# A change to a kernel

A Trainium2 kernel in raw Bass. Each change is traced through the code before it is run; then its result is given, and at the end why.

## The inputs

From the reference program:

~~~python
kernel_name = 'mk_adj_resnorm_d2_adj_r2_2051e1'
_drawn_inputs = setup_inputs
def setup_inputs(seed: int=0):
    np.random.seed(seed)
    _w = jnp.asarray
    def _rec_inputs():
        import jax
        import jax.numpy as jnp
        _gk = jax.random.key(seed)
        x = -0.000929 + 1 * jax.random.normal(jax.random.fold_in(_gk, 1), (8192, 64), jnp.float32)
        _a = jax.random.bernoulli(jax.random.fold_in(_gk, 2), 0.000976562, (8192, 8192))
        _a = jnp.logical_or(_a, jnp.swapaxes(_a, -1, -2))
        _a = jnp.logical_or(_a, jnp.eye(8192, dtype=bool))
        _af = _a.astype(jnp.float32)
        _af = _af * jax.random.uniform(jax.random.fold_in(_gk, 3), (8192, 8192), jnp.float32, 0.05, 0.0423436)
        adj = _af
        return (x, adj)
    x, adj = _rec_inputs()
    def _L0_gnn_setup():
        import jax, jax.numpy as jnp
        import numpy as np
        N, F_IN, F_OUT, K = (8192, 64, 64, 3)
        key = jax.random.key(seed)
        k1, k2, k3, k4 = jax.random.split(key, 4)
        x = jax.random.normal(k1, (N, F_IN), dtype=jnp.float32)
        L_tilde = jax.random.normal(k2, (N, N), dtype=jnp.float32) / np.float32(np.sqrt(N))
        stdv = 1.0 / np.sqrt(F_OUT)
        weights = jax.random.uniform(k3, (K + 1, F_IN, F_OUT), dtype=jnp.float32, minval=-stdv, maxval=stdv)
        bias = jax.random.uniform(k4, (F_OUT,), dtype=jnp.float32, minval=-stdv, maxval=stdv)
        return {'x': x, 'L_tilde': L_tilde, 'weights': weights, 'bias': bias}
    _L0_gnn_all = _L0_gnn_setup()
    _L0_gnn_in = {k: v for k, v in _L0_gnn_all.items() if k in ('weights', 'bias')}
    del _L0_gnn_all
    def _L1_gnn_setup():
        import jax, jax.numpy as jnp
        import numpy as np
        N = 5000
        DIM = 64
        F_CONST = 1.0
        B_CONST = 0.1
        R_CONST = 0.01
        key = jax.random.key(seed)
        k1, k2 = jax.random.split(key)
        t = jnp.zeros((1,), dtype=jnp.float32)
        x = jax.random.uniform(k1, (N, DIM), dtype=jnp.float32)
        A = jax.random.uniform(k2, (N, N), dtype=jnp.float32)
        return {'t': t, 'x': x, 'A': A}
    _L1_gnn_all = _L1_gnn_setup()
    _L1_gnn_in = {k: v for k, v in _L1_gnn_all.items() if k in ('t',)}
    del _L1_gnn_all
    return {'x': x, 'adj': adj, 'L0_gnn_weights': _L0_gnn_in['weights'], 'L0_gnn_bias': _L0_gnn_in['bias'], 'L1_gnn_t': _L1_gnn_in['t']}
def setup_inputs(seed=0):
    import zlib
    import numpy as np
    out = dict(_drawn_inputs(seed))
    spreads = {}
    factors = {}
    for name, (base, spread) in spreads.items():
        noise = np.random.default_rng([zlib.crc32(name.encode()), seed]).standard_normal(out[name].shape)
        drawn = base * np.exp(spread * noise) if base else spread * noise
        out[name] = jnp.asarray(drawn.astype(out[name].dtype))
    for name, factor in factors.items():
        out[name] = (out[name] * factor).astype(out[name].dtype)
    return out
~~~

## The kernel

This version passes the check below. Lines that stand in the diff are not repeated here, as marked.

~~~python
from contextlib import ExitStack
import concourse.bass as bass
from concourse import mybir
# ... lines 4 to 9 stand in the diff
CUT = 6
EPS = 1e-5
# ... lines 12 to 72 stand in the diff
        sq = sb("sq", [P, tiles, feat])
# ... lines 74 to 103 stand in the diff
                    sp.reg_alu(col_at, col_at, nb, op=ALU.mod)
# ... lines 105 to 121 stand in the diff
                    sp.reg_alu(col_at, col_at, 0, op=ALU.max)
                else:
# ... lines 124 to 186 stand in the diff
            nc.gpsimd.memset(turn_w[:], 0.0).then_inc(s_ident, 1)
            pool.wait_ge(s_ident, 1)
            nc.gpsimd.affine_select(out=turn_w[:, 0, feat:P], in_=turn_w[:, 0, feat:P],
                                    compare_op=ALU.not_equal, fill=1.0, base=0,
                                    pattern=[[-1, feat]], channel_multiplier=1).then_inc(s_ident, 1)
# ... lines 192 to 257 stand in the diff
                for t in range(tiles):
                    last = nc.tensor.matmul(turned[:, t, :], turn_in[:, t * P:(t + 1) * P],
# ... lines 260 to 298 stand in the diff
                dve.drain()
                nc.vector.tensor_tensor(src, src, mean.unsqueeze(2).broadcast_to([P, tiles, feat]),
                                        ALU.subtract)
                dve.drain()
                nc.vector.tensor_tensor(sq[:], src, src, ALU.mult)
                dve.drain()
# ... lines 305 to 386 stand in the diff
    from concourse.bass_utils import run_bass_kernel_spmd
    n, feat = x.shape
    wide = 512
    nb, tiles = n // wide, wide // P
    adj, x = np.asarray(adj), np.asarray(x)
    a_blocks = np.ascontiguousarray(
        adj.reshape(nb, wide, nb, tiles, P).transpose(0, 2, 4, 3, 1))
    x_rows = np.ascontiguousarray(x.reshape(nb, tiles, P, feat).transpose(2, 0, 1, 3))
    arrays = {"a_blocks": a_blocks, "x_rows": x_rows, "x_cols": np.ascontiguousarray(x.T),
              "weights": np.ascontiguousarray(L0_gnn_weights), "bias": np.ascontiguousarray(L0_gnn_bias)}
    nc = bacc.Bacc("TRN2", target_bir_lowering=False, num_devices=1)
    args = [nc.dram_tensor(k, v.shape, F32, kind="ExternalInput").ap() for k, v in arrays.items()]
    out = nc.dram_tensor("out", (nb, P, tiles, feat), F32, kind="ExternalOutput").ap()
    chebyshev_program(nc, *args, out)
    result = run_bass_kernel_spmd(nc, [arrays], core_ids=[0])
    got = result.results[0]["out"]
    return np.ascontiguousarray(got.transpose(0, 2, 1, 3).reshape(n, feat))
~~~

## The check

Each version is built for the chip and then run in the instruction-level simulator with its race detector on. The run must end, and the outputs must be finite and agree with the reference within bounds. A version can fail by a data race, a semaphore race, a deadlock, NaN or inf, wrong values, a read of memory that it has not written, or a refusal by the build. The simulator fills memory that was never written with NaN and refuses most reads of bytes that still belong to an earlier tile.

## Change 1, to the kernel above

~~~diff
--- before.py
+++ after.py
@@ -4,6 +4,7 @@
 P = 128
 ALU = mybir.AluOpType
 F32 = mybir.dt.float32
+F32R = mybir.dt.float32r
 ACT = mybir.ActivationFunctionType
 AX_X = mybir.AxisListType.X
 SLOTS = 4
@@ -12,61 +13,88 @@
 F_CONST, B_CONST, R_CONST = 1.0, 0.1, 0.01
 DOWN, UP2, DOWN3, LAST = range(4)
 NOW = (0, 1, 0, 1)
+DIAGONAL = (DOWN, DOWN3)
 class Row:
     def __init__(self, sweep, r, n, before):
         self.sweep, self.r, self.n, self.before = sweep, r, n, before
-        short = n if isinstance(n, int) else CUT
-        needed = short - 2 if sweep in (UP2, DOWN3) else short - 1
-        self.close_at = max(0, min(2, needed))
-        self.use_at = max(0, min(4, needed))
+        self.diagonal = sweep in DIAGONAL
+        latest = max(0, (n if isinstance(n, int) else CUT) - 1)
+        self.turn_at = min(2, latest)
+        self.use_at = min(4, latest)
 def rows(eng, nb):
-    yield Row(DOWN, 0, nb, None)
+    yield Row(DOWN, 0, nb - 1, None)
     with eng.Fori(1, nb) as r:
-        yield Row(DOWN, r, nb, (DOWN, r - 1))
+        yield Row(DOWN, r, nb - 1, (DOWN, r - 1))
     before = (DOWN, nb - 1)
-    for n in range(1, CUT):
-        yield Row(UP2, nb - n, n, before)
-        before = (UP2, nb - n)
-    with eng.Fori(CUT, nb + 1) as n:
-        yield Row(UP2, nb - n, n, (UP2, nb + 1 - n))
+    for n in range(CUT):
+        yield Row(UP2, nb - 1 - n, n, before)
+        before = (UP2, nb - 1 - n)
+    with eng.Fori(CUT, nb) as n:
+        yield Row(UP2, (nb - 1) - n, n, (UP2, nb - n))
     before = (UP2, 0)
-    for n in range(1, CUT):
-        yield Row(DOWN3, n - 1, n, before)
-        before = (DOWN3, n - 1)
-    with eng.Fori(CUT, nb + 1) as n:
-        yield Row(DOWN3, n - 1, n, (DOWN3, n - 2))
-    yield Row(LAST, 0, nb, (DOWN3, nb - 1))
-    with eng.Fori(1, nb - CUT + 1) as r:
-        yield Row(LAST, r, nb - r, (LAST, r - 1))
-    for n in range(CUT - 1, 0, -1):
-        yield Row(LAST, nb - n, n, (LAST, nb - n - 1))
-def blocks(eng, row, split):
-    if isinstance(row.n, int) and row.n <= split:
-        yield from range(row.n)
+    for n in range(CUT):
+        yield Row(DOWN3, n, n, before)
+        before = (DOWN3, n)
+    with eng.Fori(CUT, nb - 1) as n:
+        yield Row(DOWN3, n, n, (DOWN3, n - 1))
+    yield Row(DOWN3, nb - 1, nb - 1, (DOWN3, nb - 2))
+    yield Row(LAST, 0, nb - 1, (DOWN3, nb - 1))
+    with eng.Fori(1, nb - CUT) as r:
+        yield Row(LAST, r, (nb - 1) - r, (LAST, r - 1))
+    for n in range(CUT - 1, -1, -1):
+        yield Row(LAST, nb - 1 - n, n, (LAST, nb - 2 - n))
+def blocks(eng, row):
+    first = row.use_at + 1
+    if isinstance(row.n, int) and row.n <= first:
+        yield from range(max(1, row.n))
         return
-    yield from range(split)
-    with eng.Fori(split, row.n) as k:
+    yield from range(first)
+    with eng.Fori(first, row.n) as k:
         yield k
+def at(k, position):
+    return isinstance(k, int) and k == position
+def column(row, k, nb):
+    if row.sweep == DOWN:
+        return (row.r + 1 + k) % nb
+    if row.sweep == UP2:
+        return (nb - 1) - k
+    if row.sweep == DOWN3:
+        return k
+    return row.r + 1 + k
+class Count:
+    def __init__(self, eng, name, top, start=0):
+        self.eng, self.top = eng, top
+        self.reg = eng.alloc_register(name)
+        eng.reg_mov(self.reg, start)
+    def value(self):
+        return self.eng.snap(self.reg, min_val=0, max_val=self.top)
+    def add(self, by=1):
+        self.eng.reg_add(self.reg, self.reg, by)
 def chebyshev_program(nc: bass.Bass, a_blocks, x_rows, x_cols, weights, bias, out):
     nb, _, _, _, wide = a_blocks.shape
     tiles = wide // P
+    half = tiles // 2
     feat = x_cols.shape[0]
-    assert feat == 64 and wide == 512 and nb % SLOTS == 0
-    row_count = 4 * nb
+    off_diagonal = nb * (nb - 1)
+    assert feat == 64 and wide == 512 and (off_diagonal // 2) % SLOTS == 0
+    many = 4 * nb * nb * tiles
     with ExitStack() as ctx:
-        def sb(name, shape):
-            return ctx.enter_context(nc.sbuf_tensor(name, shape, F32))
+        def sb(name, shape, dtype=F32):
+            return ctx.enter_context(nc.sbuf_tensor(name, shape, dtype))
         def psum(name, shape):
             return ctx.enter_context(nc.psum_tensor(name, shape, F32))
         def sem(name):
             return ctx.enter_context(nc.semaphore(name))
         a_ring = sb("a_ring", [P, SLOTS, tiles * wide])
-        operand = sb("operand", [P, nb, tiles, 2, feat])
-        staged_op = sb("staged_op", [P, tiles, 2 * feat])
+        a_diag = sb("a_diag", [P, 2, tiles * wide])
+        a_high = sb("a_high", [P, 2, tiles * wide], F32R)
+        a_low = sb("a_low", [P, 2, tiles * wide], F32R)
+        operand = sb("operand", [P, nb, tiles, 2, 2, feat], F32R)
+        staged = sb("staged", [P, tiles, 2, 2 * feat], F32R)
         cols = sb("cols", [P, nb, wide])
         natural = sb("natural", [P, nb, tiles, feat])
         turn_in = sb("turn_in", [P, wide])
-        zero = sb("zero", [P, tiles, feat])
+        zero = sb("zero", [P, wide])
         bias_all = sb("bias_all", [P, feat])
         turn_w = sb("turn_w", [P, 3, P])
         h = sb("h", [P, tiles, feat])
@@ -74,30 +102,36 @@
         stat = sb("stat", [P, 2, tiles])
         acc = psum("acc", [P, 2, wide])
         turned = psum("turned", [P, tiles, P])
-        s_x = sem("s_x")
+        s_x = [sem(f"s_x{c}") for c in range(4)]
         s_const = sem("s_const")
         s_ident = sem("s_ident")
         s_opinit = sem("s_opinit")
         s_slot = [sem(f"s_slot{i}") for i in range(SLOTS)]
         s_landed = sem("s_landed")
-        s_staged = sem("s_staged")
+        s_diag = sem("s_diag")
+        s_high = sem("s_high")
+        s_low = sem("s_low")
+        s_high_d = sem("s_high_d")
+        s_low_d = sem("s_low_d")
+        s_staged_a = sem("s_staged_a")
+        s_staged_p = sem("s_staged_p")
         s_tile = sem("s_tile")
+        s_zeroed = sem("s_zeroed")
         s_turnin = sem("s_turnin")
         s_turned = sem("s_turned")
-        s_row = sem("s_row")
+        s_result = sem("s_result")
+        s_bank = sem("s_bank")
         s_var = sem("s_var")
         s_std = sem("s_std")
         s_out = sem("s_out")
         block = ctx.enter_context(nc.Block())
         @block.sync
         def _(sp):
-            quads = sp.alloc_register("quads")
-            former = sp.alloc_register("former")
-            row_at = sp.alloc_register("row_at")
-            col_at = sp.alloc_register("col_at")
-            edge = sp.alloc_register("edge")
-            for reg in (quads, former, row_at, col_at, edge):
-                sp.reg_mov(reg, 0)
+            quads = Count(sp, "quads", many)
+            former = Count(sp, "former", many)
+            row_at, col_at, edge = (sp.alloc_register(name) for name in ("row_at", "col_at", "edge"))
+            sp.reg_mov(row_at, 0)
+            sp.reg_mov(col_at, 1)
             def step(sweep):
                 if sweep == DOWN:
                     sp.reg_add(col_at, col_at, 1)
@@ -105,17 +139,19 @@
                     sp.reg_alu(edge, col_at, row_at, op=ALU.is_equal)
                     sp.reg_add(row_at, row_at, edge)
                     sp.reg_add(col_at, col_at, edge)
+                    sp.reg_add(col_at, col_at, edge)
                     sp.reg_alu(col_at, col_at, nb, op=ALU.mod)
                 elif sweep == UP2:
+                    sp.reg_alu(col_at, col_at, 1, op=ALU.subtract)
                     sp.reg_alu(edge, col_at, row_at, op=ALU.is_equal)
                     sp.reg_alu(row_at, row_at, edge, op=ALU.subtract)
+                    sp.reg_alu(row_at, row_at, 0, op=ALU.max)
                     sp.reg_alu(edge, edge, nb, op=ALU.mult)
-                    sp.reg_alu(col_at, col_at, 1, op=ALU.subtract)
                     sp.reg_alu(col_at, col_at, edge, op=ALU.max)
                     sp.reg_alu(col_at, col_at, nb - 1, op=ALU.min)
                 elif sweep == DOWN3:
+                    sp.reg_add(col_at, col_at, 1)
                     sp.reg_alu(edge, col_at, row_at, op=ALU.is_equal)
-                    sp.reg_add(col_at, col_at, 1)
                     sp.reg_add(row_at, row_at, edge)
                     sp.reg_alu(edge, edge, -nb, op=ALU.mult)
                     sp.reg_add(col_at, col_at, edge)
@@ -124,63 +160,142 @@
                     sp.reg_add(col_at, col_at, 1)
                     sp.reg_alu(edge, col_at, nb, op=ALU.is_equal)
                     sp.reg_add(row_at, row_at, edge)
+                    sp.reg_alu(col_at, col_at, nb, op=ALU.mod)
                     sp.reg_alu(edge, edge, row_at, op=ALU.mult)
-                    sp.reg_alu(col_at, col_at, nb, op=ALU.mod)
+                    sp.reg_add(col_at, col_at, edge)
+                    sp.reg_alu(edge, edge, 1, op=ALU.min)
                     sp.reg_add(col_at, col_at, edge)
             def quad(sweep, first=False):
-                q = sp.snap(quads, min_val=0, max_val=(nb * nb * 4) // SLOTS)
-                f = sp.snap(former, min_val=0, max_val=(nb * nb * 4) // SLOTS)
+                q, f = quads.value(), former.value()
                 for s in range(SLOTS):
                     if not first or s == SLOTS - 1:
                         oldest = (s + 1) % SLOTS
                         sp.wait_ge(s_slot[oldest], 16 * (q if oldest else q + 1))
                         sp.sem_inc(s_landed, 1)
                     if not first:
-                        sp.wait_ge(s_tile, f * (SLOTS * tiles) + (s + 1) * tiles)
+                        sp.wait_ge(s_low, f * (SLOTS * 2) + (s + 1) * 2)
                     r = sp.snap(row_at, min_val=0, max_val=nb - 1)
                     c = sp.snap(col_at, min_val=0, max_val=nb - 1)
                     sp.dma_start(a_ring[:, s, :],
                                  a_blocks[r, c].rearrange("p t i -> p (t i)")).then_inc(s_slot[s], 16)
                     step(sweep)
-                sp.reg_add(quads, quads, 1)
+                quads.add()
                 if not first:
-                    sp.reg_add(former, former, 1)
+                    former.add()
             quad(DOWN, first=True)
-            with sp.Fori(1, nb * nb // SLOTS) as _q:
+            with sp.Fori(1, off_diagonal // SLOTS) as _q:
                 quad(DOWN)
-            tri = nb * (nb + 1) // 2 // SLOTS
-            for sweep, start in ((UP2, (nb - 1, nb - 1)), (DOWN3, (0, 0)), (LAST, (0, 0))):
+            triangle = off_diagonal // 2 // SLOTS
+            for sweep, start in ((UP2, (nb - 2, nb - 1)), (DOWN3, (1, 0)), (LAST, (0, 1))):
                 sp.reg_mov(row_at, start[0])
                 sp.reg_mov(col_at, start[1])
-                with sp.Fori(0, tri) as _q:
+                with sp.Fori(0, triangle) as _q:
                     quad(sweep)
-            total = nb * nb // SLOTS + 3 * tri
             for s in range(1, SLOTS):
-                sp.wait_ge(s_slot[s], 16 * total)
+                sp.wait_ge(s_slot[s], 16 * (off_diagonal // SLOTS + 3 * triangle))
                 sp.sem_inc(s_landed, 1)
             sp.wait_ge(s_out, 16 * nb)
         @block.scalar
         def _(act):
+            def load_diagonal(r, place):
+                act.dma_start(a_diag[:, place, :], a_blocks[r, r].rearrange("p t i -> p (t i)")
+                              ).then_inc(s_diag, 16)
             for c in range(4):
                 part = slice(c * nb // 4, (c + 1) * nb // 4)
-                act.dma_start(natural[:, part], x_rows[:, part]).then_inc(s_x, 16)
+                act.dma_start(natural[:, part], x_rows[:, part]).then_inc(s_x[c], 16)
             act.dma_start(cols[feat:P], x_cols.rearrange("f (b i) -> f b i", i=wide)).then_inc(s_const, 16)
+            load_diagonal(0, 0)
+            act.dma_start(bias_all[:, :], bias.rearrange("(a f) -> a f", a=1).broadcast_to([P, feat])
+                          ).then_inc(s_const, 16)
             act.wait_ge(s_ident, 3)
             act.dma_start(turn_w[0:feat, 0, 0:feat], weights[1]).then_inc(s_const, 16)
             act.dma_start(turn_w[feat:P, 0, 0:feat], weights[0]).then_inc(s_const, 16)
             act.dma_start(turn_w[0:feat, 2, 0:feat], weights[3]).then_inc(s_const, 16)
             act.dma_start(turn_w[feat:P, 2, 0:feat], weights[2]).then_inc(s_const, 16)
-            act.dma_start(bias_all[:, :], bias.rearrange("(a f) -> a f", a=1).broadcast_to([P, feat])
-                          ).then_inc(s_const, 16)
-            def root(count):
-                act.wait_ge(s_var, count)
-                nc.scalar.activation(stat[:, 1, :], stat[:, 1, :], ACT.Sqrt).then_inc(s_std, 1)
-            with act.Fori(0, nb) as r:
-                root(r + 1)
-            with act.Fori(0, nb) as r:
-                root(r + (nb + 1))
-                act.wait_ge(s_row, r + (3 * nb + 1))
-                act.dma_start(out[r], natural[:, r]).then_inc(s_out, 16)
+            total = Count(act, "total", many)
+            ring = Count(act, "ring", many)
+            slot_no = Count(act, "slot_no", SLOTS - 1)
+            diag = Count(act, "diag", many)
+            loads = Count(act, "loads", many)
+            closed = Count(act, "closed", many)
+            norms = Count(act, "norms", many)
+            freed = Count(act, "freed", many)
+            tile_freed = Count(act, "tile_freed", many)
+            col_at = act.alloc_register("col_at")
+            handled = [0]
+            def round_block(source, ready, done):
+                high = a_high[:, total.value() % 2, :]
+                for g in range(2):
+                    if handled[0] >= 2:
+                        act.wait_ge(s_tile, freed.value() + (g + 1) * half)
+                    if g == 0:
+                        act.wait_ge(*ready())
+                    part = slice(g * half * wide, (g + 1) * half * wide)
+                    act.activation(high[:, part], source[:, part], ACT.Copy).then_inc(done, 1)
+                if handled[0] >= 2:
+                    freed.add(tiles)
+            def stage():
+                col = act.snap(col_at, min_val=0, max_val=nb - 1)
+                for t in range(half):
+                    if handled[0] >= 1:
+                        act.wait_ge(s_tile, tile_freed.value() + (t + 1))
+                    act.activation(staged[:, t].rearrange("p a f -> p (a f)"),
+                                   operand[:, col, t].rearrange("p a s f -> p (a s f)"), ACT.Copy
+                                   ).then_inc(s_staged_a, 1)
+                if handled[0] >= 1:
+                    tile_freed.add(tiles)
+                total.add()
+                handled[0] += 1
+            def diagonal_block(first):
+                if first:
+                    loads.add()
+                place = (loads.value() + 1) % 2
+                round_block(a_diag[:, place, :], lambda: (s_diag, 16 * loads.value()), s_high_d)
+                diag.add()
+            for row in rows(act, nb):
+                for k in blocks(act, row):
+                    if at(k, row.use_at) and row.before:
+                        sweep, before = row.before
+                        if sweep in (DOWN3, LAST):
+                            norms.add()
+                            act.wait_ge(s_var, norms.value())
+                            act.activation(stat[:, 1, :], stat[:, 1, :], ACT.Sqrt).then_inc(s_std, 1)
+                        if sweep in DIAGONAL:
+                            diagonal_block(first=False)
+                            act.reg_mov(col_at, before)
+                        closed.add()
+                        act.wait_ge(s_result, closed.value())
+                        if sweep in DIAGONAL:
+                            stage()
+                        if sweep == LAST:
+                            act.dma_start(out[before], natural[:, before]).then_inc(s_out, 16)
+                    if at(row.n, 0):
+                        break
+                    if handled[0] == 0:
+                        act.wait_ge(s_opinit, 1)
+                    slot = slot_no.value()
+                    round_block(a_ring[:, slot, :], lambda: (s_landed, ring.value() + 1), s_high)
+                    act.reg_mov(col_at, column(row, k, nb))
+                    stage()
+                    ring.add()
+                    slot_no.add()
+                    act.reg_alu(slot_no.reg, slot_no.reg, SLOTS, op=ALU.mod)
+                if row.diagonal:
+                    split_before = diag.value()
+                    diagonal_block(first=True)
+                    act.reg_mov(col_at, row.r)
+                    stage()
+                    if not (row.sweep == DOWN3 and at(row.r, nb - 1)):
+                        act.reg_mov(col_at, (row.r + 1) % nb)
+                        if row.before:
+                            act.wait_ge(s_low_d, split_before * 2)
+                        load_diagonal(act.snap(col_at, min_val=0, max_val=nb - 1), loads.value() % 2)
+            norms.add()
+            act.wait_ge(s_var, norms.value())
+            act.activation(stat[:, 1, :], stat[:, 1, :], ACT.Sqrt).then_inc(s_std, 1)
+            closed.add()
+            act.wait_ge(s_result, closed.value())
+            act.dma_start(out[nb - 1], natural[:, nb - 1]).then_inc(s_out, 16)
         @block.gpsimd
         def _(pool):
             nc.gpsimd.memset(zero[:], 0.0)
@@ -192,66 +307,69 @@
             nc.gpsimd.affine_select(out=turn_w[:, 1, feat:P], in_=turn_w[:, 1, feat:P],
                                     compare_op=ALU.not_equal, fill=1.0, base=-feat,
                                     pattern=[[-1, feat]], channel_multiplier=1).then_inc(s_ident, 1)
-            former = pool.alloc_register("former")
-            row_no = pool.alloc_register("row_no")
+            closed = Count(pool, "closed", many)
+            tile_freed = Count(pool, "tile_freed", many)
             col_at = pool.alloc_register("col_at")
-            pool.reg_mov(former, 0)
-            pool.reg_mov(row_no, 0)
+            handled = [0]
             pool.wait_ge(s_opinit, 1)
-            def stage(col, first):
-                f = pool.snap(former, min_val=0, max_val=nb * nb * 4 * tiles)
-                for t in range(tiles):
-                    if not first:
-                        pool.wait_ge(s_tile, f + (t + 1))
-                    nc.gpsimd.tensor_copy(staged_op[:, t, :],
-                                          operand[:, col, t].rearrange("p s f -> p (s f)")
-                                          ).then_inc(s_staged, 1)
-                if not first:
-                    pool.reg_add(former, former, tiles)
-            started = False
+            def wait_for_result():
+                pool.wait_ge(s_result, closed.value())
+            def stage():
+                col = pool.snap(col_at, min_val=0, max_val=nb - 1)
+                for t in range(half, tiles):
+                    if handled[0] >= 1:
+                        pool.wait_ge(s_tile, tile_freed.value() + (t + 1))
+                    nc.gpsimd.tensor_copy(staged[:, t].rearrange("p a f -> p (a f)"),
+                                          operand[:, col, t].rearrange("p a s f -> p (a s f)")
+                                          ).then_inc(s_staged_p, 1)
+                if handled[0] >= 1:
+                    tile_freed.add(tiles)
+                handled[0] += 1
             for row in rows(pool, nb):
-                number = pool.snap(row_no, min_val=0, max_val=row_count)
-                for k in blocks(pool, row, row.use_at + 1):
-                    if isinstance(k, int) and k == 0 and row.sweep in (UP2, DOWN3):
-                        pool.drain()
-                        nc.gpsimd.tensor_copy(operand[:, row.r, :, 1 - NOW[row.sweep], :], zero[:])
-                        pool.drain()
-                    if row.sweep == DOWN:
-                        col = (row.r + k) % nb
-                    elif row.sweep == UP2:
-                        col = (nb - 1) - k
-                    elif row.sweep == DOWN3:
-                        col = k
-                    else:
-                        col = row.r + k
-                    pool.reg_mov(col_at, col)
-                    col = pool.snap(col_at, min_val=0, max_val=nb - 1)
-                    if isinstance(k, int) and k == row.use_at and row.before:
-                        pool.wait_ge(s_row, number)
-                    stage(col, first=not started)
-                    started = True
-                pool.reg_add(row_no, row_no, 1)
+                for k in blocks(pool, row):
+                    if at(k, row.use_at) and row.before:
+                        sweep, before = row.before
+                        closed.add()
+                        if sweep in DIAGONAL:
+                            pool.reg_mov(col_at, before)
+                            wait_for_result()
+                            stage()
+                    if at(row.n, 0):
+                        break
+                    pool.reg_mov(col_at, column(row, k, nb))
+                    if at(k, row.use_at) and row.before and row.before[0] not in DIAGONAL:
+                        wait_for_result()
+                    stage()
+                if row.diagonal:
+                    pool.reg_mov(col_at, row.r)
+                    if at(row.n, 0) and row.before:
+                        wait_for_result()
+                    stage()
         @block.tensor
         def _(pe):
-            block_no = pe.alloc_register("block_no")
-            slot_no = pe.alloc_register("slot_no")
-            row_no = pe.alloc_register("row_no")
-            rows_off = pe.alloc_register("rows_off")
-            for reg in (block_no, slot_no, row_no, rows_off):
-                pe.reg_mov(reg, 0)
-            def multiply(bank, first):
-                b = pe.snap(block_no, min_val=0, max_val=nb * nb * 4)
-                slot = pe.snap(slot_no, min_val=0, max_val=SLOTS - 1)
-                pe.wait_ge(s_landed, b + 1)
+            total = Count(pe, "total", many)
+            ring = Count(pe, "ring", many)
+            diag = Count(pe, "diag", many)
+            row_no = Count(pe, "row_no", many)
+            banks = Count(pe, "banks", many, start=1)
+            def multiply(bank, start, on_diagonal=False):
+                x = total.value()
+                high, low = a_high[:, x % 2, :], a_low[:, x % 2, :]
+                count, split = (diag, s_low_d) if on_diagonal else (ring, s_low)
+                y = count.value()
                 for t in range(tiles):
-                    pe.wait_ge(s_staged, b * tiles + (t + 1))
-                    nc.tensor.matmul(acc[:, bank, :], staged_op[:, t, :],
-                                     a_ring[:, slot, t * wide:(t + 1) * wide],
-                                     start=first and t == 0, stop=False,
-                                     skip_group_check=True).then_inc(s_tile, 1)
-                pe.reg_add(block_no, block_no, 1)
-                pe.reg_add(slot_no, slot_no, 1)
-                pe.reg_alu(slot_no, slot_no, SLOTS, op=ALU.mod)
+                    if t % half == 0:
+                        pe.wait_ge(split, y * 2 + (t // half + 1))
+                    pe.wait_ge(s_staged_a if t < half else s_staged_p, x * half + (t % half + 1))
+                    part = slice(t * wide, (t + 1) * wide)
+                    nc.tensor.matmul(acc[:, bank, :], staged[:, t, 0, :], high[:, part],
+                                     start=start and t == 0, stop=False, skip_group_check=True)
+                    nc.tensor.matmul(acc[:, bank, :], staged[:, t, 0, :], low[:, part],
+                                     start=False, stop=False, skip_group_check=True)
+                    nc.tensor.matmul(acc[:, bank, :], staged[:, t, 1, :], high[:, part],
+                                     start=False, stop=False, skip_group_check=True).then_inc(s_tile, 1)
+                total.add()
+                count.add()
             def turn(sweep, number):
                 pe.wait_ge(s_turnin, number)
                 kind = {DOWN: 0, UP2: 1, DOWN3: 2, LAST: 1}[sweep]
@@ -260,39 +378,57 @@
                                             turn_w[:, kind, :], start=True, stop=True)
                 last.then_inc(s_turned, 1)
             for row in rows(pe, nb):
-                number = pe.snap(row_no, min_val=0, max_val=row_count)
-                bank = number % 2
+                number = row_no.value()
+                bank, bank_before = number % 2, (number + 1) % 2
                 if row.before:
-                    pe.wait_ge(s_row, pe.snap(rows_off, min_val=0, max_val=row_count))
-                    pe.reg_add(rows_off, rows_off, 1)
-                for k in blocks(pe, row, max(1, row.close_at + 1)):
-                    if isinstance(k, int) and k == row.close_at and row.before:
+                    pe.wait_ge(s_bank, banks.value())
+                    banks.add()
+                for k in blocks(pe, row):
+                    if at(k, row.turn_at) and row.before:
                         turn(row.before[0], number)
-                    multiply(bank, isinstance(k, int) and k == 0)
-                pe.reg_add(row_no, row_no, 1)
-            turn(LAST, row_count)
+                    if at(k, row.use_at) and row.before and row.before[0] in DIAGONAL:
+                        multiply(bank_before, False, on_diagonal=True)
+                    if at(row.n, 0):
+                        break
+                    multiply(bank, at(k, 0))
+                if row.diagonal:
+                    multiply(bank, at(row.n, 0), on_diagonal=True)
+                elif at(row.n, 0):
+                    nc.tensor.matmul(acc[:, bank, :], zero[:, 0:P], zero[:, :], start=True, stop=False,
+                                     skip_group_check=True).then_inc(s_zeroed, 1)
+                row_no.add()
+            turn(LAST, 4 * nb)
         @block.vector
         def _(dve):
-            dve.wait_ge(s_x, 64)
-            nc.vector.memset(operand[:, :, :, 1, :], 0.0)
-            nc.vector.tensor_copy(operand[:, :, :, 0, :], natural[:]).then_inc(s_opinit, 1)
-            nc.vector.memset(turn_in[:], 0.0)
-            dve.drain()
-            dve.wait_ge(s_const, 6 * 16)
-            dve.wait_ge(s_ident, 3)
-            block_no = dve.alloc_register("block_no")
-            row_no = dve.alloc_register("row_no")
-            norm_no = dve.alloc_register("norm_no")
-            length = dve.alloc_register("length")
-            count = dve.alloc_register("count")
-            dve.reg_mov(norm_no, 0)
-            dve.reg_mov(block_no, 0)
-            dve.drain()
-            dve.reg_mov(row_no, 0)
+            nc.vector.memset(operand[:, :, :, :, 1, :].bitcast(F32), 0.0)
+            for c in range(4):
+                part = slice(c * nb // 4, (c + 1) * nb // 4)
+                dve.wait_ge(s_x[c], 16)
+                nc.vector.tensor_copy(operand[:, part, :, 0, 0, :], natural[:, part])
+                dve.drain()
+                last = nc.vector.tensor_tensor(operand[:, part, :, 1, 0, :], natural[:, part],
+                                               operand[:, part, :, 0, 0, :], ALU.subtract)
+            last.then_inc(s_opinit, 1)
+            dve.sem_inc(s_bank, 1)
+            total = Count(dve, "total", many)
+            ring = Count(dve, "ring", many)
+            slot_no = Count(dve, "slot_no", SLOTS - 1)
+            diag = Count(dve, "diag", many)
+            loads = Count(dve, "loads", many)
+            row_no = Count(dve, "row_no", many)
+            norms = Count(dve, "norms", many)
             halves = (slice(0, feat), slice(feat, P))
+            def split_block(source, count, ready, done):
+                x, y = total.value(), count.value()
+                for g in range(2):
+                    part = slice(g * half * wide, (g + 1) * half * wide)
+                    dve.wait_ge(ready, y * 2 + (g + 1))
+                    nc.vector.tensor_tensor(a_low[:, x % 2, part], source[:, part],
+                                            a_high[:, x % 2, part], ALU.subtract).then_inc(done, 1)
+                total.add()
+                count.add()
             def layer_norm(dst, src):
                 mean, var = stat[:, 0, :], stat[:, 1, :]
-                dve.drain()
                 nc.vector.tensor_reduce(out=mean, in_=src, op=ALU.add, axis=AX_X)
                 dve.drain()
                 nc.vector.tensor_scalar(mean, mean, 1.0 / feat, None, ALU.mult)
@@ -305,82 +441,120 @@
                 nc.vector.tensor_reduce(out=var, in_=sq[:], op=ALU.add, axis=AX_X)
                 dve.drain()
                 nc.vector.tensor_scalar(var, var, 1.0 / feat, EPS, ALU.mult, ALU.add).then_inc(s_var, 1)
-                dve.reg_add(norm_no, norm_no, 1)
-                dve.wait_ge(s_std, dve.snap(norm_no, min_val=1, max_val=2 * nb))
+                norms.add()
+                dve.wait_ge(s_std, norms.value())
                 nc.vector.reciprocal(var, var)
                 dve.drain()
                 return nc.vector.tensor_tensor(dst, src, var.unsqueeze(2).broadcast_to([P, tiles, feat]),
                                                ALU.mult)
-            def close(sweep, r, number):
+            def gather_result(sweep, r, bank):
                 now = NOW[sweep]
                 mine, other = halves[now], halves[1 - now]
-                bank = (number + 1) % 2
+                if sweep in DIAGONAL:
+                    nc.vector.tensor_copy(turn_in[other], cols[other, r])
                 if sweep == DOWN:
-                    nc.vector.tensor_copy(turn_in[other], cols[other, r])
                     nc.vector.tensor_copy(turn_in[mine], acc[mine, bank]).then_inc(s_turnin, 1)
-                    dve.drain()
-                    nc.vector.tensor_copy(cols[mine, r], turn_in[mine])
-                    nc.vector.scalar_tensor_tensor(out=cols[other, r], in0=acc[other, bank], scalar=2.0,
-                                                   in1=cols[other, r], op0=ALU.mult, op1=ALU.subtract)
-                elif sweep == UP2:
+                elif sweep == LAST:
+                    nc.vector.tensor_tensor(turn_in[mine], acc[mine, bank], cols[mine, r], ALU.add
+                                            ).then_inc(s_turnin, 1)
+                else:
                     nc.vector.scalar_tensor_tensor(out=turn_in[mine], in0=acc[mine, bank], scalar=2.0,
                                                    in1=cols[mine, r], op0=ALU.mult, op1=ALU.add
                                                    ).then_inc(s_turnin, 1)
-                    dve.drain()
-                    nc.vector.tensor_copy(cols[mine, r], turn_in[mine])
-                    nc.vector.scalar_tensor_tensor(out=cols[other, r], in0=acc[other, bank], scalar=2.0,
-                                                   in1=cols[other, r], op0=ALU.mult, op1=ALU.subtract)
-                elif sweep == DOWN3:
-                    nc.vector.tensor_copy(turn_in[other], cols[other, r])
-                    nc.vector.scalar_tensor_tensor(out=turn_in[mine], in0=acc[mine, bank], scalar=2.0,
-                                                   in1=cols[mine, r], op0=ALU.mult, op1=ALU.add
-                                                   ).then_inc(s_turnin, 1)
-                    dve.drain()
-                    nc.vector.tensor_copy(cols[other, r], acc[other, bank])
-                else:
-                    nc.vector.tensor_tensor(turn_in[mine], acc[mine, bank], cols[mine, r], ALU.add
-                                            ).then_inc(s_turnin, 1)
+            def store_operand(r, side, value):
+                nc.vector.tensor_copy(operand[:, r, :, 0, side, :], value)
+                dve.drain()
+                return nc.vector.tensor_tensor(operand[:, r, :, 1, side, :], value,
+                                               operand[:, r, :, 0, side, :], ALU.subtract)
+            def store_result(sweep, r, number):
                 dve.wait_ge(s_turned, number)
-                by_rows = turned[:, :, feat:P]
-                share = turned[:, :, 0:feat]
+                side = 1 - NOW[sweep]
+                by_rows, share = turned[:, :, feat:P], turned[:, :, 0:feat]
                 if sweep == DOWN:
-                    nc.vector.tensor_copy(operand[:, r, :, 1 - now, :], by_rows)
-                    nc.vector.tensor_tensor(natural[:, r], natural[:, r], share, ALU.add
-                                            ).then_inc(s_row, 1)
+                    nc.vector.tensor_tensor(natural[:, r], natural[:, r], share, ALU.add)
+                    store_operand(r, side, by_rows).then_inc(s_result, 1)
                 elif sweep == UP2:
-                    nc.vector.tensor_copy(operand[:, r, :, 1 - now, :], by_rows).then_inc(s_row, 1)
+                    store_operand(r, side, by_rows).then_inc(s_result, 1)
                 elif sweep == DOWN3:
                     nc.vector.tensor_tensor(h[:], natural[:, r], share, ALU.add)
                     dve.drain()
                     nc.vector.tensor_tensor(h[:], h[:], bias_all[:].unsqueeze(1).broadcast_to([P, tiles, feat]),
                                             ALU.add)
+                    dve.drain()
                     layer_norm(natural[:, r], h[:])
                     dve.drain()
-                    nc.vector.tensor_copy(operand[:, r, :, 1 - now, :], natural[:, r]).then_inc(s_row, 1)
+                    store_operand(r, side, natural[:, r]).then_inc(s_result, 1)
                 else:
                     outer = stat[:, 0, :]
                     nc.vector.tensor_tensor(sq[:], natural[:, r], by_rows, ALU.mult)
+                    nc.vector.tensor_scalar(h[:], natural[:, r], -B_CONST, F_CONST, ALU.mult, ALU.add)
                     dve.drain()
                     nc.vector.tensor_reduce(out=outer, in_=sq[:], op=ALU.add, axis=AX_X)
                     dve.drain()
                     nc.vector.tensor_scalar(outer, outer, R_CONST, None, ALU.mult)
-                    nc.vector.tensor_scalar(h[:], natural[:, r], -B_CONST, F_CONST, ALU.mult, ALU.add)
                     dve.drain()
                     nc.vector.tensor_tensor(h[:], h[:], outer.unsqueeze(2).broadcast_to([P, tiles, feat]),
                                             ALU.subtract)
                     dve.drain()
                     nc.vector.tensor_tensor(h[:], h[:], natural[:, r], ALU.add)
-                    layer_norm(natural[:, r], h[:]).then_inc(s_row, 1)
+                    dve.drain()
+                    layer_norm(natural[:, r], h[:]).then_inc(s_result, 1)
+            def keep_sums(sweep, r, bank):
+                now = NOW[sweep]
+                mine, other = halves[now], halves[1 - now]
+                if sweep in (DOWN, UP2):
+                    nc.vector.scalar_tensor_tensor(out=cols[other, r], in0=acc[other, bank], scalar=2.0,
+                                                   in1=cols[other, r], op0=ALU.mult, op1=ALU.subtract)
+                    nc.vector.tensor_copy(cols[mine, r], turn_in[mine]).then_inc(s_bank, 1)
+                elif sweep == DOWN3:
+                    nc.vector.tensor_copy(cols[other, r], acc[other, bank]).then_inc(s_bank, 1)
+                else:
+                    dve.sem_inc(s_bank, 1)
             for row in rows(dve, nb):
-                dve.drain()
-                dve.reg_mov(length, row.n)
-                dve.reg_alu(count, length, 1, op=ALU.max)
-                dve.reg_add(block_no, block_no, count)
-                dve.reg_add(row_no, row_no, 1)
-                tiles_by = dve.snap(block_no, min_val=1, max_val=nb * nb * 4)
-                number = dve.snap(row_no, min_val=1, max_val=row_count)
-                dve.wait_ge(s_tile, tiles_by * tiles)
-                close(row.sweep, row.r, number)
+                number = row_no.value()
+                bank_before = (number + 1) % 2
+                blocks_before = total.value()
+                multiplied = blocks_before
+                for k in blocks(dve, row):
+                    if at(k, row.turn_at) and row.before:
+                        sweep, before = row.before
+                        dve.drain()
+                        if sweep in (UP2, LAST) and at(before, nb - 1):
+                            dve.wait_ge(s_zeroed, 1)
+                        else:
+                            dve.wait_ge(s_tile, blocks_before * tiles)
+                        if sweep == DOWN:
+                            dve.wait_ge(s_const, 6 * 16)
+                        gather_result(sweep, before, bank_before)
+                    if at(k, row.use_at) and row.before:
+                        sweep, before = row.before
+                        if row.sweep == DOWN3:
+                            nc.vector.tensor_copy(operand[:, row.r, :, :, 1, :],
+                                                  zero[:].rearrange("p (t a f) -> p t a f", a=2, f=feat))
+                            dve.drain()
+                        store_result(sweep, before, number)
+                        if sweep in DIAGONAL:
+                            place = (loads.value() + 1) % 2
+                            split_block(a_diag[:, place, :], diag, s_high_d, s_low_d)
+                            multiplied = total.value()
+                    if at(row.n, 0):
+                        break
+                    split_block(a_ring[:, slot_no.value(), :], ring, s_high, s_low)
+                    slot_no.add()
+                    dve.reg_alu(slot_no.reg, slot_no.reg, SLOTS, op=ALU.mod)
+                if row.diagonal:
+                    loads.add()
+                    place = (loads.value() + 1) % 2
+                    split_block(a_diag[:, place, :], diag, s_high_d, s_low_d)
+                if row.before:
+                    if row.before[0] in DIAGONAL:
+                        dve.wait_ge(s_tile, multiplied * tiles)
+                    keep_sums(*row.before, bank_before)
+                row_no.add()
+            dve.drain()
+            dve.wait_ge(s_zeroed, 2)
+            gather_result(LAST, nb - 1, (4 * nb + 1) % 2)
+            store_result(LAST, nb - 1, 4 * nb)
 def kernel(x, adj, L0_gnn_weights, L0_gnn_bias, L1_gnn_t):
     import numpy as np
     import concourse.bacc as bacc
~~~

### Trace

1. The hunks, in order.
 - Constants: `F32R`, `DIAGONAL`.
 - `Row`, `rows`, `blocks`: diagonal blocks leave the streams. `column` and `Count` are new.
 - Buffers: `a_diag`, `a_high`, `a_low`, a wider `operand`, `staged` and `zero`. `s_x` is split, and about ten semaphores are new.
 - sync: new `step` walks; slots are released by `s_low`.
 - scalar: rounds blocks, stages tiles 0-1, loads diagonals, takes roots, stores out.
 - gpsimd: stages tiles 2-3.
 - tensor: three matmuls per tile, a second diagonal pass into `bank_before`, and a zero matmul.
 - vector: low splits, and `close` cut into gather, store and keep.

2. Space per partition, nb=16. The ring takes 32768; diag, high and low 3×16384=49152; operand 16·4·2·2·64·4=65536; staged 4096; cols 32768; natural 16384; turn_in and zero 4096; bias 256; turn_w 1536; h and sq 2048; stat 32. The total is 208672 bytes. The Trainium skill's SBUF page leaves about 208 KiB, so about 4200 remain. PSUM holds two banks of `acc` and one of `turned`.

3. Do the sync walks match `column`?
 - DOWN starts at (0,1) and runs to 15. Column 0 then equals the row, giving (1,2). Row 14 ends at 14==14, giving (15, 16 mod 16=0).
 - UP2 starts at (14,15); column 14 equals the row, so row 13, column min(16,15)=15.
 - DOWN3: (1,0), then column 1==1, row 2, column 1-16 clamped to 0.
 - LAST: (0,15), then 16, row 1, column 0+1+1=2.
 
 The counts are 240+3·120=600=150·4, and the final wait 16·150 fits.

4. Ring reuse: `sp.wait_ge(s_low, f * (SLOTS * 2) + (s + 1) * 2)`. Quad 1, slot 0 waits for 2, both halves of block 0. DVE's split waits for `s_high`, so the ACT read has finished too. `s_landed` rises after slot 0 in quad 0, then slot 1 at quad 1 with 16·1. Each slot is waited for before its next DMA.

5. Diagonal buffers. Row r reads place r%2; the load of r+1 goes to (r+1)%2, last read by row r-1's second pass. At r=1, `split_before`=2, so `s_low_d`≥4 covers first(0) and second(0). This needs `snap` to keep the old value after the add; the tensor block of the passing version also used its snapped `b` across register changes between uses only before the add, so it does not settle this. The language's `snap()` yields a value from a register, and its lowering is not printed. Only one diagonal DMA is in flight, since ACT has already waited for 16·loads. At DOWN 15 the next load is block 0 into place 0, while second(15) still reads place 1.

6. High/low double buffering. At x=2, ACT waits `s_tile`≥2 for half 0 and ≥4 for half 1, so block 0 is released half by half. DVE writes low only after `s_high`, which orders it behind those same matmuls. Staging at x waits for tile t of x-1: `tile_freed`=(x-1)·4, plus t+1. PE waits x·2+(t%2+1) on each staging semaphore. `freed` begins only once `handled`≥2, so it equals (x-2)·4. All counts agree.

7. Arithmetic of the two diagonal passes. In DOWN row r, side 1 of column r is still zero in the first pass, so `acc[other]` gains nothing. After T1 is stored, the second pass adds A_rr·T1. `acc[mine]` then holds its diagonal term twice, but `gather_result` has already taken it. UP2 adds the columns above r. DOWN3 needs side 1 of column r at zero: `if row.sweep == DOWN3` clears it before `store_result`, and the first pass is staged after `s_result`. LAST takes cols>r and adds the kept `acc[other]`, which includes the diagonal.

8. Does clearing or storing race a stage? At DOWN3 row r, column r was last staged in an earlier sweep, already covered by DVE's `s_tile` wait. Streams in row r read only k<r. A store into column before=r-1 meets its reader at k=n-1, never below `use_at`=min(4,n-1). In DOWN the early columns are r+1..r+4 and r-1 is k=14. UP2 reads r+1 at k=n-1. Pool with n=0 at DOWN3 row 0 takes `if at(row.n, 0) and row.before: wait_for_result()`.

9. PSUM banks. Row j waits `s_bank`≥j: the initial 1 plus j-1 keeps, and the last keep frees row j-2. Could the second diagonal matmul meet a DVE read in `bank_before`? `turn` waits `s_turnin`, incremented by the instruction that reads `acc[mine]`; DVE reads that bank again only after `dve.wait_ge(s_tile, multiplied * tiles)`. In LAST, `dve.sem_inc(s_bank, 1)` is a sequencer increment, but DVE has waited for `s_turned`, which follows the read's completion.

10. Empty rows. UP2 row 15 and LAST row 15 have n=0. The zero matmul with `start=True` defines all of the bank, and `s_zeroed` 1 and 2 are awaited. The final bank is (64+1)%2=1, and row number 63 used bank 1. `zero` is written by the first pool memset, and PE reaches it after later pool copies have incremented. UP2 row 14 gathers row 15 as 2·0+cols, as needed. Kind 1 weights are zero for the stale half, which DOWN has filled with finite data.

11. Deadlock at small n: DOWN3 row 1 has `turn_at`=`use_at`=0. DVE gathers after all previous matmuls; PE turns; DVE writes var; ACT takes the root, rounds the diagonal, waits for the result; DVE stores, then splits on `s_high_d`, already issued. PE's `s_bank` wait there is met by the keep at the end of DVE's row 0. At DOWN row 1, k=2, PE needs only low splits 0 and 1 before the turn. No cycle appears.

12. Legality. Both operands of the three matmuls are F32R, the zero matmul is F32 on both. GpSimd touches SBUF only. Each DVE instruction has at most one PSUM input, satisfying the PSUM page. The initial memset has nested dims 16,4,2,64, but the first three merge at stride 128. Products high·high, high·low and low·high omit only low·low.

13. Constants and norms. `s_const` gets six DMAs, and 96 is awaited before the first gather. `turn_in` is fully written in DOWN before its first turn, so the dropped memset leaves no gap. Norms total 32 on both ACT and DVE. The drain removed at the head of `layer_norm` is replaced by a drain before each call.

14. Forecast: a pass. The riskiest new access is the second diagonal accumulation into `bank_before`, closed by `turn`'s wait on `s_turnin` and DVE's wait on `multiplied`. What remains is builder behaviour: `snap` across later adds, register count, and F32R handling.

Verdict before the run: it passes the check (chance of passing: 77 in 100).

### Result

The version passed the check.

## Why change 1 passed

A near version failed with a data race:

~~~text
RaceCondition: Single-core race (core 0)
WRITE(turn_in) without proper synchronization with prior op READ(turn_in) which is DVE instruction #83, but this WRITE is only synchronized with DVE instructions through #81.
Prior Instruction I-22305 : DVE TensorCopy out=[dt.float32@cols_set:R[DVE_tmp_22308][[8192, 64], [1, 512]]] in=[dt.float32@turn_in_set:[[512, 64], [1, 512]]]  update:S[s_bank]++1
Current Instruction I-21945 : DVE TensorCopy out=[dt.float32@turn_in_set:[[512, 64], [1, 512]]] in=[dt.float32@acc_set:R[DVE_tmp_21954][[1024, 64], [1, 512]]]  update:S[s_turnin]++1
~~~

From that version to this one:

~~~diff
--- before.py
+++ after.py
@@ -410,5 +410,5 @@
                                                operand[:, part, :, 0, 0, :], ALU.subtract)
             last.then_inc(s_opinit, 1)
-            nc.vector.memset(turn_in[:], 0.0).then_inc(s_bank, 1)
+            dve.sem_inc(s_bank, 1)
             total = Count(dve, "total", many)
             ring = Count(dve, "ring", many)
@@ -519,4 +519,5 @@
                     if at(k, row.turn_at) and row.before:
                         sweep, before = row.before
+                        dve.drain()
                         if sweep in (UP2, LAST) and at(before, nb - 1):
                             dve.wait_ge(s_zeroed, 1)
@@ -551,4 +552,5 @@
                     keep_sums(*row.before, bank_before)
                 row_no.add()
+            dve.drain()
             dve.wait_ge(s_zeroed, 2)
             gather_result(LAST, nb - 1, (4 * nb + 1) % 2)
~~~

The easiest place to break is the reuse of the single `turn_in` buffer by DVE itself. `keep_sums` ends a row with `nc.vector.tensor_copy(cols[mine, r], turn_in[mine]).then_inc(s_bank, 1)`; at the next row's `turn_at`, `gather_result` overwrites `turn_in`. That is a write after a read on one engine. No wait there covers the read: the matmuls that the `s_tile` wait counts were issued before PE waited on `s_bank` for that copy.

The near version lacked the drain. Its message names exactly this pair: prior TensorCopy from `turn_in` into `cols` with `s_bank`++1 (#83), current TensorCopy from `acc` into `turn_in` with `s_turnin`++1, synchronized only through #81. The rule, taken from the message, is that DVE program order alone does not order them for the checker. The passing version has `dve.drain()` before the waits and gather, and a second before the final gather. The kernel before the change drained at the head of each row, ahead of `close`.

The replacement of the `turn_in` memset by `dve.sem_inc(s_bank, 1)` does not touch the reported pair. The Trainium skill shows missing waits harming same-engine read-after-write on trn2; it measures no write-after-read, so the near version's effect on a chip is open and not run.

The trace in hindsight. The pass was forecast without examining the deciding place: step 9 orders PSUM banks, and step 13 checks drains only around `layer_norm` and the dropped memset. The read of `turn_in` in `keep_sums` against the next `gather_result` was never tested, and the drain before that gather never cited. Recounted and right: 208672 bytes with about 4200 left, 600 ring blocks, `s_low_d`≥4 at row 1, `s_const` 96, 32 norms, final bank 1. Step 5 rested on unprinted `snap()` behaviour, and step 14 listed register count and F32R handling; the pass settles those doubts for the build and simulator only.

To carry over. When a raw DVE loop is split into gather, store and keep phases over one scratch buffer, check that a drain, or a wait that covers that read, stands between the last read of the buffer in one row and its first write in the next, the final gather after the loop included.
